# A change to a kernel

A Trainium2 kernel in raw Bass. Each change is traced through the code before it is run; then its result is given, and at the end why.

## The inputs

From the reference program:

~~~python
kernel_name = 'mk_recurrent_d2_jaxref_r8_dbd1b8'
~~~

The reference program's inputs, by name, type and shape:

~~~text
L0_attn_hidden_states: float32 [8, 256, 256]
L0_attn_wq: float32 [256, 256]
L0_attn_bq: float32 [256]
L0_attn_wk: float32 [256, 256]
L0_attn_bk: float32 [256]
L0_attn_wv: float32 [256, 256]
L0_attn_bv: float32 [256]
L0_attn_wo: float32 [256, 256]
L0_attn_bo: float32 [256]
L0_ffn_Wr: float32 [8, 256]
L0_ffn_Wg: float32 [8, 176, 256]
L0_ffn_Wu: float32 [8, 176, 256]
L0_ffn_Wd: float32 [8, 256, 176]
L0_ffn_Wsg: float32 [352, 256]
L0_ffn_Wsu: float32 [352, 256]
L0_ffn_Wsd: float32 [256, 352]
L1_attn_Wq: float32 [2048, 256]
L1_attn_Wk: float32 [2048, 256]
L1_attn_Wv: float32 [2048, 256]
L1_attn_Wg: float32 [2048, 256]
L1_attn_Wo: float32 [256, 2048]
L1_attn_Ws1: float32 [16, 256]
L1_attn_Ws2: float32 [1024, 16]
L1_attn_bs2: float32 [1024]
L1_attn_g_norm_weight: float32 [128]
L1_ffn_rg_w: float32 [16, 256]
L1_ffn_ru_w: float32 [16, 256]
L1_ffn_extra_scale: float32 [16]
L1_ffn_extra_bias: float32 [16]
L1_ffn_Wg: float32 [16, 176, 256]
L1_ffn_Wu: float32 [16, 176, 256]
L1_ffn_Wd: float32 [16, 256, 176]
L1_ffn_Sg: float32 [352, 256]
L1_ffn_Su: float32 [352, 256]
L1_ffn_Sd: float32 [256, 352]
~~~

## The kernel

This version passes the check below. Parts that the changes do not touch are left out, as marked.

~~~python
from contextlib import ExitStack
import numpy as np
import concourse.bass as bass
from concourse import mybir
F32 = mybir.dt.float32
BF16 = mybir.dt.bfloat16
F32R = mybir.dt.float32r
ALU = mybir.AluOpType
ACT = mybir.ActivationFunctionType
AX = mybir.AxisListType
P = 128
BATCH, SEQ, D = 8, 256, 256
TOK = BATCH * SEQ
KC = D // P
TILES = TOK // P
# ... lines 16 to 18 left out
ST = SEQ // P
# ... lines 20 to 29 left out
E1, F1, K1, FS1 = 16, 176, 4, 352
NH1, DK, M = 16, 128, 64
HW = KC * (DK + DK + 2 * DK)
HALF = DK // 2
R1 = 16
SCALE1 = DK ** -0.5
CLAMP = 32.0
PAIR1 = NH1 // 2
RG = 32
RS = 3 * RG
GUW = 2 * F0
EW = KC * GUW + 2 * D
FS_CHUNKS = -(-FS0 // P)
SW = 2 * KC * FS0 + FS_CHUNKS * D
NB0 = TOK * K0 // P + E0 - 1
# ... lines 45 to 51 stand in the diff
W0F = W0Q + 4 * KC * D
W1O = NH1 * HW
WCOLS = W1O + NH1 * D
W0V = W1O
W0S = W0F
assert W0V + HPQ * CT * D <= WCOLS and W0F + E0 * EW <= (NH1 - 2) * HW and E1 * EW <= WCOLS
def w1_head(h):
    return (NH1 - 1 - h) * HW
class Count:
    def __init__(self, sem, per, base=0):
        self.sem, self.per, self.base = sem, per, base
    def at(self, turn, n):
        return turn * self.per + (self.base + n)
def build(nc, A, out, phases=3):
    with ExitStack() as ctx:
        def sb(name, shape, dt=F32):
            return ctx.enter_context(nc.sbuf_tensor(name, shape, dt))
        def sem(name):
            return ctx.enter_context(nc.semaphore(name))
# ... lines 71 to 73 left out
        x_res = sb("x_res", [P, TILES, D])
# ... lines 75 to 98 left out
        room = {"attention": S_AT, "blocks": S_AT, "stay": S_AT, "slots": S_AT, "experts": S_AT, "route1": LEFT}
        used = {"attention": 0, "blocks": 0, "stay": 0, "slots": 0, "experts": 0, "route1": S_AT}
        def carve(loop, *shape, parts=P, dt=F32):
            n = int(np.prod(shape))
            words = n if dt is not BF16 else (n + 1) // 2
            at = used[loop]
            used[loop] += words
            assert used[loop] <= room[loop], (loop, used[loop], room[loop])
            ap = work[0:parts, at:at + words]
            if dt is not F32:
                ap = ap.bitcast(dt)[:, 0:n]
            if len(shape) == 1:
                return ap
            names = "abcd"[:len(shape)]
            return ap.rearrange(f"p ({' '.join(names)}) -> p {' '.join(names)}",
                                **dict(zip(names, shape)))
# ... lines 115 to 122 left out
        class Norm:
            def __init__(self, loop, tiles, banks, shared=False, all_xn=None):
# ... lines 125 to 132 left out
                self.xn_ready = count(loop + "_xn_ready", tiles)
# ... lines 134 to 139 left out
                self.xn = None if all_xn is not None else carve(loop, tiles, D)
                self.xT = carve(loop, KC, tiles * P)
            def xn_of(self, t, c):
                return self.xn[:, c, :] if self.all_xn is None else self.all_xn[:, t * self.T + c, :]
# ... lines 144 to 152 left out
            def dve_scale(self, dve, t, x_now):
                dve.wait_ge(self.rstd_done.sem, self.rstd_done.at(t, 1))
                for c in range(self.T):
                    dve.tensor_scalar(self.xn_of(t, c), x_now(c, 1).rearrange("p a d -> p (a d)"),
                                      self.mean[:, c, 0:1], self.rstd[:, c:c + 1], ALU.subtract, ALU.mult)\
                       .then_inc(self.xn_ready.sem, 1)
# ... lines 159 to 167 left out
            def pe_turn(self, pe, t, kc, banks=None):
                if kc == 0:
                    pe.wait_ge(self.xn_ready.sem, self.xn_ready.at(t, self.T))
# ... lines 171 to 192 left out
        xb = carve("blocks", RINGX, D)
        yb = carve("blocks", RINGY, D)
# ... lines 195 to 201 left out
        XN = carve("stay", TILES, D)
# ... lines 203 to 225 left out
        class Route:
            def __init__(self, name, experts, top, blocks, words, lower, loop, keep, before=None):
                self.E, self.top, self.NB, self.words, self.lower = experts, top, blocks, words, lower
                def signal(what, done):
                    return Count(before.signals[what].sem, 0, done) if before else Count(sem("route_" + what), 0)
                names = "shifted", "exp_done", "mask_ready", "ranked", "rank_read", "slots_ready", "blocks_ready", "scattered"
                self.signals = {n: signal(n, 16 * TILES * K0 if n == "scattered" else 1) for n in names}
                (self.shifted, self.exp_done, self.mask_ready, self.ranked, self.rank_read, self.slots_ready,
                 self.blocks_ready, self.scattered) = self.signals.values()
                self.step_sem, self.steps = (before.step_sem, before.steps) if before else (sem("route_step"), [0])
                E = experts
# ... lines 237 to 239 left out
                self.raised = carve(loop, TILES, E) if top == K1 else None
# ... lines 241 to 246 left out
                self.best, self.first = carve(loop, TILES), carve(loop, TILES)
# ... lines 248 to 252 left out
                self.index = carve(keep, top, TILES, dt=mybir.dt.int32)
# ... lines 254 to 266 left out
            def act_gate(self, act, done):
                act.activation(self.hot, self.logits[:, :, 0:self.E], ACT.Tanh, scale=0.5).then_inc(done, 1)
            def dve_gated(self, dve, done):
                E = self.E
                dve.wait_ge(done, 1)
# ... lines 272 to 280 left out
            def dve_softmax(self, dve):
                dve.wait_ge(self.exp_done.sem, self.exp_done.at(0, 1))
                self.step(dve, dve.tensor_reduce(self.best, self.hot, AX.X, ALU.add))
                self.step(dve, dve.reciprocal(self.first, self.best))
                self.step(dve, dve.tensor_tensor(self.probs, self.hot, self.row(self.first), ALU.mult))
            def dve_select(self, dve, k):
                v = self.left if k else self.probs
                best = self.coef[:, k, :] if self.raised is None else self.best
                first = first_row[:, E1 - self.E:E1].unsqueeze(1).broadcast_to([P, TILES, self.E])
                self.step(dve, dve.tensor_reduce(best, v, AX.X, ALU.max))
                self.step(dve, dve.tensor_tensor(self.hot, v, self.row(best), ALU.is_equal))
                self.step(dve, dve.tensor_tensor(self.hot, self.hot, first, ALU.mult))
                self.step(dve, dve.tensor_reduce(self.first, self.hot, AX.X, ALU.max))
                self.step(dve, dve.tensor_tensor(self.sel[:, k, :, :], self.hot, self.row(self.first), ALU.is_equal))
                if k < self.top - 1:
                    self.step(dve, dve.scalar_tensor_tensor(self.left, self.sel[:, k, :, :], -3.0e38, v, ALU.mult, ALU.add))
                if self.raised is not None:
# ... lines 298 to 307 left out
            def pe_rank(self, pe, bank):
                E = self.E
# ... lines 310 to 317 left out
            def dve_slots_of(self, dve, bank):
                E = self.E
# ... lines 320 to 329 left out
                self.step(dve, dve.tensor_tensor(cube, low, self.blocks.unsqueeze(1).broadcast_to([P, E, E]), ALU.mult))
                self.step(dve, dve.tensor_reduce(self.start, cube, AX.X, ALU.add))
                self.step(dve, dve.tensor_tensor(self.end, self.start, self.blocks, ALU.add))
                self.step(dve, dve.scalar_tensor_tensor(rank, self.start.unsqueeze(1).broadcast_to([P, TILES, E]), float(P),
                                                        rank, ALU.mult, ALU.add))
                for k in range(self.top):
                    self.step(dve, dve.tensor_tensor(self.hot, self.sel[:, k, :, :], rank, ALU.mult))
                    self.step(dve, dve.tensor_reduce(self.at[:, k, :], self.hot, AX.X, ALU.add))
                dve.tensor_copy(self.index, self.at).then_inc(self.slots_ready.sem, 1)
            def dve_owners(self, dve):
                E, NB = self.E, self.NB
                cube = self.cube
                dve.wait_ge(self.slots_ready.sem, self.slots_ready.at(0, 1))
                self.step(dve, dve.tensor_tensor(cube, block_row[:, 0:NB].unsqueeze(2).broadcast_to([P, NB, E]),
                                                 self.end.unsqueeze(1).broadcast_to([P, NB, E]), ALU.is_ge))
                self.step(dve, dve.tensor_reduce(self.owner, cube, AX.X, ALU.add))
                dve.tensor_scalar(self.expert, self.owner, float(E - 1), float(self.words), ALU.min, ALU.mult)\
                   .then_inc(self.blocks_ready.sem, 1)
            def pool_scatter(self, pool, rows, c, k, src):
                pool.indirect_dma_start(out=rows, out_offset=bass.IndirectOffsetOnAxis(ap=self.index[:, k, c:c + 1], axis=0),
                                        in_=src, in_offset=None).then_inc(self.scattered.sem, 16)
            def at_all(self):
                return 16 * TILES * self.top
        route0 = Route("layer0", E0, K0, NB0, EW, lower0, "stay", "stay")
        xg0 = nc.dram_tensor("xg0", (NB0 * P, D), F32, kind="Internal").ap()
        yg0 = nc.dram_tensor("yg0", (NB0 * P, D), F32, kind="Internal").ap()
        experts0 = weights[:, W0F:W0F + E0 * EW]
        shared0 = weights[:, W0SH:W0SH + SW]
        UNITS = NB0 + TILES
        ZERO_PARTS = -(-NB0 // TILES) - (-NB1 // TILES)
        x_turned, x_copied, gu_done, th_ready = sem("x_turned"), sem("x_copied"), sem("gu_done"), sem("th_ready")
        half_step, h_ready, h_turned, hT_copied = sem("half_step"), sem("h_ready"), sem("h_turned"), sem("hT_copied")
        y_done, y_copied = sem("y_done"), sem("y_copied")
        xb_loaded = [sem(f"xb_loaded{n}") for n in range(RINGX)]
        y_stored = [sem(f"y_stored{n}") for n in range(RINGY)]
        yk_loaded = [sem(f"yk_loaded{n}") for n in range(2)]
        h_cleared = sem("h_cleared")
        z_step, z_ready, out_th_ready, z_gated, z_mixed, x1_ready = (
            sem(n) for n in ("z_step", "z_ready", "out_th_ready", "z_gated", "z_mixed", "x1_ready"))
# ... lines 369 to 377 left out
        def head_of(n):
            bb, mt, j, rows = pair_of(n // 2)
            return mt * (NH0 // KC) + rows[n % 2] * HPQ + j
        def pe_queries_keys(pe, t, mt):
# ... lines 382 to 384 left out
            for which, bank, done in ((0, 2 + mt, q_done), (1, 4 + mt, k_done)):
# ... lines 386 to 388 left out
                last.then_inc(done.sem, 1)
        def pe_attention0(pe, t):
# ... lines 391 to 409 left out
            def beside(s):
                if s == 0:
                    if t:
                        pe.wait_ge(s0_ready.sem, s0_ready.at(t - 1, 1))
                    values(0)
                if s == 1:
                    if t:
                        pe.wait_ge(s0_ready.sem, s0_ready.at(t - 1, 2))
                    values(1)
                if s == 3:
                    pe.wait_ge(v_ready.sem, v_ready.at(t, 2 * HPQ))
                    if t == 0:
                        logits(0)
                if t == TURNS - 2 and s == 22:
                    pe.wait_ge(o_copied.sem, o_copied.at(t, 1))
                    route0.pe_rank(pe, 6)
                if t < TURNS - 1:
                    if s == 5:
                        if t == 0:
                            pe.wait_ge(lg0_copied.sem, lg0_copied.at(0, 1))
                        norm0.pe_turn(pe, t + 1, 0, [rows7, rows7])
                    if s == 7:
                        pe.wait_ge(norm0.xT_ready.sem, norm0.xT_ready.at(t + 1, 1))
                        norm0.pe_turn(pe, t + 1, 1, [rows7, rows7])
                    if s == 10:
                        pe.wait_ge(norm0.xT_ready.sem, norm0.xT_ready.at(t + 1, 2))
                        logits(t + 1)
                if t == 0 and s == 12:
                    pe.wait_ge(lg0_copied.sem, lg0_copied.at(1, 1))
                    bias_row()
            def scores(s):
                bb, mt, j, rows = pair_of(s)
# ... lines 442 to 449 left out
                heads = [(2 * (s % 2) + hh, qT[32 * r:32 * r + 32, mt, :], kTm[32 * r:32 * r + 32, j, mt, :])
                         for hh, r in enumerate(rows)]
# ... lines 452 to 469 left out
            def pv(s):
                bb, mt, j, rows = pair_of(s)
# ... lines 472 to 479 left out
                for hh in range(2):
                    pe.wait_ge(probT_ready.sem, probT_ready.at(t, 2 * s + hh + 1))
                    r = 32 * rows[hh]
                    pe.matmul(ps[r:r + 32, 6 + bb, at:at + SEQ], v0[:, j, ST * bb, mt * P + r:mt * P + r + 32],
                              probT[:, s % 2, hh, 0:SEQ], start=j == 0, stop=False, skip_group_check=True)
                for hh in range(2):
                    r = 32 * rows[hh]
# ... lines 487 to 509 left out
            for s in range(SLOTS + LAG + 1):
                if s < SLOTS:
                    scores(s)
                    beside(s)
# ... lines 514 to 583 left out
        def dve_attention0(dve, t):
# ... lines 585 to 612 left out
            def x_next(c, n):
                return x_res[:, (t + 1) * CT + c:(t + 1) * CT + c + n, :]
            def beside(s):
                if t == 0 and s == 13:
                    dve.wait_ge(bias_done0, 1)
                    dve.tensor_tensor(out_bias[:, :], ps[:, 7, D:2 * D], out_bias[:, :], ALU.add).then_inc(bias_ready0, 1)
                if t < TURNS - 1:
                    if s == 1:
                        norm0.dve_stats(dve, t + 1, x_next)
                    if s == 3:
                        norm0.dve_scale(dve, t + 1, x_next)
                if t == TURNS - 2:
                    if s == 13:
                        dve.wait_ge(lg0_copied.sem, lg0_copied.at(t + 1, 1))
                        route0.dve_shift(dve, route0.logits, route0.left)
                    if s == 16:
                        route0.dve_softmax(dve)
                    if s == 17:
                        route0.dve_select(dve, 0)
                    if s == 19:
                        route0.dve_select(dve, 1)
                    if s == 20:
                        route0.dve_mask(dve)
                    if s == 24:
                        route0.dve_slots_of(dve, 6)
                    if s == 27:
                        route0.dve_owners(dve)
# ... lines 640 to 642 left out
            for s in range(SLOTS + LAG):
# ... lines 644 to 653 left out
                beside(s)
# ... lines 655 to 668 left out
        def pe_blocks0(pe):
# ... lines 670 to 674 left out
            def turn_x(n):
                m = n - NB0 - BEHIND
                if n < NB0:
                    pe.wait_ge(xb_loaded[n % RINGX], 16 * (n // RINGX + 1))
# ... lines 679 to 682 left out
                if n < UNITS:
                    src = xb[:, n % RINGX, :] if n < NB0 else XN[:, n - NB0, :]
                    for kc in range(KC):
                        last = pe.transpose(ps[:, n % 2, kc * P:(kc + 1) * P], src[:, kc * P:(kc + 1) * P], ident[:, :])
# ... lines 687 to 765 left out
            for kc in range(KC):
                norm1.pe_turn(pe, 0, kc, [ps[:, 2, 0:SEQ], ps[:, 3, 0:SEQ]])
# ... lines 768 to 775 left out
        def act_blocks0(act):
            def copy_x(n):
# ... lines 778 to 782 left out
                part = slice(0 if n < UNITS else D, D if n < NB0 + BEHIND else 2 * D)
                act.copy(xbT[:, n % 2, part], ps[:, n % 2, part]).then_inc(x_copied, 1)
# ... lines 785 to 790 left out
            def copy_y(b):
                act.wait_ge(y_done, b + 1)
                if b >= RINGY:
                    act.wait_ge(y_stored[b % RINGY], 16 * (b // RINGY))
                act.copy(yb[:, b % RINGY, :], ps[:, 6 + b % 2, 0:D]).then_inc(y_copied, 1)
# ... lines 796 to 799 left out
            def out_tanh(c):
# ... lines 801 to 803 left out
                act.activation(out_thb[:, c % 2, :], zb[:, c % RINGY, :], ACT.Tanh, scale=0.25).then_inc(out_th_ready, 1)
# ... lines 805 to 821 left out
            for kc in range(KC):
                norm1.act_copy(act, 0, kc, [ps[:, 2, 0:SEQ], ps[:, 3, 0:SEQ]])
# ... lines 824 to 829 left out
            route1.act_gate(act, lg1_gated)
        def dve_blocks0(dve):
# ... lines 832 to 849 left out
            def combine(c):
                n = NB0 + c
                z = zb[:, c % RINGY, :]
                dve.wait_ge(y_done, n + 1)
                dve.wait_ge(yk_loaded[c % 2], 32 * (c // 2 + 1))
                if c >= RINGY:
                    dve.wait_ge(x1_ready, c - RINGY + 1)
# ... lines 857 to 861 left out
            def gate_out(c):
                z = zb[:, c % RINGY, :]
                dve.wait_ge(out_th_ready, c + 1)
                dve.scalar_tensor_tensor(z, out_thb[:, c % 2, :], 1.0, z, ALU.add, ALU.mult).then_inc(z_gated, 1)
            def add_out(c):
                xs = x_res[:, c, :]
                dve.wait_ge(z_mixed, c + 1)
                dve.scalar_tensor_tensor(xs, zb[:, c % RINGY, :], 0.25, xs, ALU.mult, ALU.add).then_inc(x1_ready, 1)
            def first_tokens(c, n):
                return x_res[:, c:c + n, :]
            def norm_stats(c):
                dve.wait_ge(x1_ready, c + 1)
                dve.bn_stats(ln_stats[:, c % 2, :], x_res[:, c, :]).then_inc(ln_step, 1)
                dve.wait_ge(ln_step, c + 1)
                dve.bn_aggr(ln_mean[:, c, :], ln_stats[:, c % 2, :]).then_inc(ln_ready, 1)
            def norm_scale(c):
                dve.wait_ge(ln_pow, 2 * c + 2)
                dve.wait_ge(x_turned, min(NB0 + c + 1, UNITS))
                dve.tensor_scalar(XN[:, c, :], x_res[:, c, :], ln_mean[:, c, 0:1], ln_rstd[:, c, 1:2], ALU.subtract, ALU.mult)\
                   .then_inc(xn1_ready, 1)
            def keep_logits(m):
                n = NB0 + BEHIND + m
                dve.wait_ge(lg1_done, m + 1)
                dve.tensor_copy(route1.logits[:, m, :], ps[:, n % 2, 0:2 * E1]).then_inc(lg1_copied, 1)
# ... lines 886 to 890 left out
            for c in range(TILES):
# ... lines 892 to 903 left out
                if c == TILES - 4:
                    norm1.dve_stats(dve, 0, first_tokens)
                if c == TILES - 3:
                    norm1.dve_scale(dve, 0, first_tokens)
# ... lines 908 to 922 left out
        def pool_blocks0(pool):
            def mix(c):
                pool.wait_ge(z_gated, c + 1)
                z = zb[:, c % RINGY, :]
# ... lines 927 to 932 left out
            def fetch(c):
                if c == 0:
                    pool.wait_ge(x_turned, NB0)
                    for n in range(RINGY):
                        pool.wait_ge(y_stored[n], 16 * len(range(n, NB0, RINGY)))
                if c >= 2:
                    pool.wait_ge(z_ready, c - 1)
                for k in range(K0):
                    pool.indirect_dma_start(out=yk[:, c % 2, k, :], out_offset=None, in_=yg0[:, :],
                                            in_offset=bass.IndirectOffsetOnAxis(ap=route0.index[:, k, c:c + 1], axis=0))\
                        .then_inc(yk_loaded[c % 2], 16)
            pool.wait_ge(s0_ready.sem, s0_ready.at(TURNS - 1, 2))
            for c in range(TILES):
                if c == TILES - 3:
                    norm1.pool_all(pool, 0)
# ... lines 948 to 959 left out
        norm1 = Norm("slots", ST, [ps[:, 2, kc * SEQ:(kc + 1) * SEQ] for kc in range(KC)], shared=True)
        assert used["slots"] <= BLOCKS_AT
        s_clip = carve("slots", 2 * SEQ)
        es_both = carve("slots", 2, 2 * SEQ)
        es = es_both[:, :, 0:SEQ].rearrange("p b (c n) -> p b c n", c=ST)
        esT = es_both[:, :, SEQ:2 * SEQ]
        enz = carve("slots", 2, ST, P)
        raw = carve("slots", 2, 2, SEQ)
        rot_s = carve("slots", 2, 2, SEQ)
        qk = carve("slots", 4, 2, SEQ)
        v1 = carve("slots", 4, ST, DK)
        gate = carve("slots", 4, ST, DK)
        aT = carve("slots", 2, BLK)
        w2T = carve("slots", 2, BLK)
        okz = carve("slots", ST, 2, M)
        oks = okp = okz
        qe = carve("slots", ST, P)
        qeT = carve("slots", SEQ)
# ... lines 978 to 983 stand in the diff
        xg1 = nc.dram_tensor("xg1", (NB1 * P, D), F32, kind="Internal").ap()
# ... lines 985 to 990 stand in the diff
        qe_turned, w2_done, o_done = count("qe_turned", PAIR1), count("w2_done", NH1), count("o_done", NH1)
        og_turned, out1_done = count("og_turned", PAIR1), count("out1_done", PAIR1)
        s1_upper, es_ready = count("s1_upper", 1), count("es_ready", PAIR1)
        raw_ready, v1_ready, gate_tanh = count("raw_ready", NH1), count("v1_ready", NH1), count("gate_tanh", NH1)
        okp_ready, qeT_ready, ssq_ready = count("okp_ready", PAIR1), count("qeT_ready", PAIR1), count("ssq_ready", NH1)
        ogT_ready, s1_kept = count("ogT_ready", PAIR1), count("s1_kept", 1)
        s1_ready, s_clipped, enz_ready = count("s1_ready", 1), count("s_clipped", PAIR1), count("enz_ready", PAIR1)
        aT_ready, w2T_ready, rot_s_ready = count("aT_ready", NH1), count("w2T_ready", NH1), count("rot_s_ready", NH1)
        ok_step, oks_ready, sum_step, rs_ready = count("ok_step", 2 * PAIR1), count("oks_ready", PAIR1), count("sum_step", PAIR1), count("rs_ready", PAIR1)
        gate_ready, og_ready = count("gate_ready", NH1), count("og_ready", PAIR1)
        rot_c_ready, qk_ready, qe_ready = count("rot_c_ready", NH1), count("qk_ready", NH1), count("qe_ready", PAIR1)
        rms_step, comb_ready = count("rms_step", 2 * PAIR1), count("comb_ready", PAIR1)
        LAST = PAIR1 - 1
        def w1(h, at, n):
            at += w1_head(h % NH1)
            return weights[:, at:at + n]
        SEQ_END = BATCH - 1
        RANK_BANK = 5
        def steps(pp, part):
            stays = part != "last"
            return stays or pp < LAST, pp >= 0 and (stays or pp <= LAST), pp >= 1
        def slots_over(eng):
            eng.wait_ge(s1_kept.sem, s1_kept.at(SEQ_END, 1))
        def pe_slots(pe, t, part, beside=False):
            xT = norm1.xT
            def slot_rank(turn, bank=0):
                pe.wait_ge(norm1.xT_ready.sem, norm1.xT_ready.at(turn, KC))
# ... lines 1018 to 1020 left out
            def slot_scores(pp):
                if pp % PAIR1 == 0:
                    pe.wait_ge(s1_ready.sem, s1_ready.at(t, pp // PAIR1 + 1))
                if pp:
                    pe.wait_ge(enz_ready.sem, enz_ready.at(t, pp))
                heads = s2_split[:, pp % PAIR1 * P:(pp % PAIR1 + 1) * P]
# ... lines 1027 to 1035 left out
            def queries_keys(h):
                if h % NH1 == 0:
                    pe.wait_ge(norm1.xT_ready.sem, norm1.xT_ready.at(t, KC * (h // NH1 + 1)))
                if h % 2 == 0:
                    pe.wait_ge(w1_loaded[h // 2 % PAIR1], 16)
# ... lines 1041 to 1056 left out
            def causal_blocks(bank, key, query, done):
                pe.matmul(ps[:, bank, 0:SEQ], key[:, 0:P], query[:, 0:SEQ], start=True, stop=True)
                pe.matmul(ps[:, bank, SEQ:BLK], key[:, P:SEQ], query[:, P:SEQ], start=True, stop=True)\
                  .then_inc(done.sem, 1)
# ... lines 1061 to 1064 left out
            def scores1(pp):
# ... lines 1066 to 1069 left out
                for keys, queries, at in ((slice(0, P), slice(0, SEQ), slice(0, SEQ)),
                                          (slice(P, SEQ), slice(P, SEQ), slice(SEQ, BLK))):
                    for half in range(2):
                        for hh in range(2):
                            rows = slice(HALF * hh, HALF * hh + HALF)
                            last = pe.matmul(ps[:, 4 + hh, at], k[rows, half, keys], q[rows, half, queries],
# ... lines 1076 to 1117 left out
            def pair(pp):
                ahead, now, behind = steps(pp, part)
                if pp == LAST and ahead:
                    pe.wait_ge(enz_ready.sem, enz_ready.at(t, PAIR1))
# ... lines 1122 to 1131 left out
                if behind:
                    if beside and pp == LAST + 1:
                        pe.wait_ge(route1.rank_read.sem, route1.rank_read.at(0, 1))
# ... lines 1135 to 1150 left out
                if pp == LAST - 1 and part != "last":
                    pe.wait_ge(rot_s_ready.sem, rot_s_ready.at(t, NH1))
                    norm1.pe_all(pe, t + 1)
                if beside and pp == LAST:
                    route1.pe_rank(pe, 1)
# ... lines 1156 to 1158 left out
            if part == "before":
# ... lines 1160 to 1162 left out
            if part == "first":
# ... lines 1164 to 1171 left out
            for pp in range(1, PAIR1 + 1):
                pair(pp)
        def act_slots(act, t, part, beside=False):
# ... lines 1175 to 1192 left out
            for pp in (-1, 0) if part == "first" else range(1, PAIR1 + 1):
                ahead, now, behind = steps(pp, part)
                if pp == LAST and ahead:
# ... lines 1196 to 1223 left out
                if beside and pp == 2:
                    route1.act_exp(act, route1.probs, 0.5)
                if ahead:
                    gates(2 * pp + 3)
                if pp == LAST - 1 and part != "last":
                    norm1.act_all(act, t + 1)
            if part == "first":
                return
            act.wait_ge(out1_done.sem, out1_done.at(t, PAIR1))
            act.copy(S[:, bass.ds(t * ST, ST), :], ps[:, 7, :].rearrange("p (c d) -> p c d", c=ST)).then_inc(s1_kept.sem, 1)
        def dve_slots(dve, t, x_next, part, beside=None):
# ... lines 1235 to 1246 left out
            def lower_s1(turn, bank=0):
                dve.wait_ge(s1_upper.sem, s1_upper.at(turn, 1))
                rows = slice(2 * RG, RS)
                dve.tensor_tensor(s1_split[rows, :], ps[rows, bank, 0:SEQ], s1_split[rows, :], ALU.subtract).then_inc(s1_ready.sem, 1)
            if part == "first":
# ... lines 1252 to 1260 left out
            for pp in (-1, 0) if part == "first" else range(1, PAIR1 + 1):
                ahead, now, behind = steps(pp, part)
                n = pp + 1
                if pp == LAST and ahead:
# ... lines 1265 to 1284 left out
                                      okmax.rearrange("p c h -> p (c h)").unsqueeze(2).broadcast_to([P, ST * 2, M]), ALU.subtract)\
                       .then_inc(oks_ready.sem, 1)
                if ahead:
                    rotate(2 * n)
                if ahead:
                    gates(2 * n)
                    rotate(2 * n + 1)
                if now:
                    dve.wait_ge(okp_ready.sem, okp_ready.at(t, pp + 1))
                    dve.tensor_reduce(oksum, okp, AX.X, ALU.add).then_inc(sum_step.sem, 1)
                    dve.wait_ge(sum_step.sem, sum_step.at(t, pp + 1))
                    dve.reciprocal(rs, oksum).then_inc(rs_ready.sem, 1)
                if now:
                    keep(2 * pp, w2_done, w2T, keep_w, w2T_ready)
                    keep(2 * pp + 1, w2_done, w2T, keep_w, w2T_ready)
                if ahead:
# ... lines 1301 to 1313 stand in the diff
                if beside is not None:
                    beside(pp)
        def pool_slots(pool, t, part, beside=None):
            def rotate(h):
                pool.wait_ge(raw_ready.sem, raw_ready.at(t, h + 1))
                pool.tensor_tensor(qk[:, h % 4, :, :], raw[:, h % 2, :, :],
                                   rope[:, 0, :].unsqueeze(1).broadcast_to([P, 2, SEQ]), ALU.mult).then_inc(rot_c_ready.sem, 1)
            def rotate_end(h):
                pool.wait_ge(rot_c_ready.sem, rot_c_ready.at(t, h + 1))
                pool.wait_ge(rot_s_ready.sem, rot_s_ready.at(t, h + 1))
                pool.tensor_tensor(qk[:, h % 4, :, :], qk[:, h % 4, :, :], rot_s[:, h % 2, :, :], ALU.add)\
                    .then_inc(qk_ready.sem, 1)
            def rms(pp):
                pool.wait_ge(ssq_ready.sem, ssq_ready.at(t, 2 * pp + 2))
                four = "p c h -> p (c h)"
                pool.tensor_tensor(ms.rearrange(four), ssq.rearrange(four), eps_dk, ALU.add).then_inc(rms_step.sem, 1)
                pool.wait_ge(rms_step.sem, rms_step.at(t, 2 * pp + 1))
                pool.tensor_tensor(rstd1.rearrange(four), ms.rearrange(four), minus_half[:, 0:ST * 2], ALU.pow)\
                    .then_inc(rms_step.sem, 1)
                pool.wait_ge(rms_step.sem, rms_step.at(t, 2 * pp + 2))
                pool.tensor_tensor(comb.rearrange(four), rstd1.rearrange(four), rs.rearrange(four), ALU.mult)\
# ... lines 1335 to 1341 stand in the diff
                if ahead:
                    rotate(2 * pp + 2)
                if now:
                    pool.wait_ge(okp_ready.sem, okp_ready.at(t, pp + 1))
                    pool.tensor_tensor(qe, okp.rearrange("p c h m -> p c (h m)"), enz[:, pp % 2, :, :], ALU.mult)\
                        .then_inc(qe_ready.sem, 1)
                if ahead:
                    rotate_end(2 * pp + 2)
                    rotate(2 * pp + 3)
                    rotate_end(2 * pp + 3)
                if beside is not None:
                    beside(pp)
        x4 = carve("experts", RINGX, D)
        xb4T = carve("experts", 2, D)
        y4 = carve("experts", RINGY, D)
# ... lines 1357 to 1360 left out
        yk4 = carve("experts", 2, K1, D)
        z4 = carve("experts", RINGY, D)
# ... lines 1363 to 1366 left out
        F1_PARTS = PAIR1 + (E1 * EW - W1O + 2 * D - 1) // (2 * D)
        def again(sem, done):
            return Count(sem, 0, done)
# ... lines 1370 to 1372 left out
        x4_loaded = [again(xb_loaded[n], 16 * len(range(n, NB0, RINGX))) for n in range(RINGX)]
        y4_stored = [again(y_stored[n], 16 * len(range(n, NB0, RINGY))) for n in range(RINGY)]
# ... lines 1375 to 1378 left out
        def pe_blocks1(pe):
            offset = {}
            def expert_of(b):
                offset[b] = pe.value_load(route1.expert[0:1, b:b + 1], min_val=0, max_val=(E1 - 1) * EW)
            def turn_x(n):
                pe.wait_ge(x4_loaded[n % RINGX].sem, x4_loaded[n % RINGX].at(0, 16 * (n // RINGX + 1)))
                if n >= 2:
                    pe.wait_ge(x4_copied.sem, x4_copied.at(0, n - 1))
                for kc in range(KC):
                    last = pe.transpose(ps[:, n % 2, kc * P:(kc + 1) * P], x4[:, n % RINGX, kc * P:(kc + 1) * P], ident[:, :])
# ... lines 1389 to 1430 left out
            pe.wait_ge(route1.blocks_ready.sem, route1.blocks_ready.at(0, 1))
            expert_of(0)
            pe.wait_ge(cum_done.sem, cum_done.at(SEQ_END, PAIR1))
# ... lines 1434 to 1460 left out
        def act_blocks1(act):
# ... lines 1462 to 1472 left out
            def copy_y(b):
                act.wait_ge(y4_done.sem, y4_done.at(0, b + 1))
                if b >= RINGY:
                    act.wait_ge(y4_stored[b % RINGY].sem, y4_stored[b % RINGY].at(0, 16 * (b // RINGY)))
                act.copy(y4[:, b % RINGY, :], ps[:, 6 + b % 2, 0:D]).then_inc(y4_copied.sem, 1)
# ... lines 1478 to 1481 left out
            def out_tanh(c):
# ... lines 1483 to 1485 left out
                act.activation(out_th4[:, c % 2, :], z4[:, c % RINGY, :], ACT.Tanh, scale=0.25).then_inc(out_th4_ready.sem, 1)
# ... lines 1487 to 1505 left out
        def dve_blocks1(dve):
# ... lines 1507 to 1524 left out
            def combine(c):
                n = NB1 + c
                z = z4[:, c % RINGY, :]
                dve.wait_ge(y4_done.sem, y4_done.at(0, n + 1))
                dve.wait_ge(yk4_loaded[c % 2].sem, yk4_loaded[c % 2].at(0, 16 * K1 * (c // 2 + 1)))
                dve.scalar_tensor_tensor(z, yk4[:, c % 2, 0, :], route1.coef[:, 0, c:c + 1], ps[:, 6 + n % 2, 0:D],
                                         ALU.mult, ALU.add).then_inc(y4_copied.sem, 1)
                dve.wait_ge(y4_copied.sem, y4_copied.at(0, n + 1))
                for k in range(1, K1):
                    done, at = (z4_step, c * (K1 - 2) + k) if k < K1 - 1 else (z4_ready, c + 1)
                    dve.scalar_tensor_tensor(z, yk4[:, c % 2, k, :], route1.coef[:, k, c:c + 1], z, ALU.mult, ALU.add)\
                       .then_inc(done.sem, 1)
                    if k < K1 - 1:
                        dve.wait_ge(done.sem, done.at(0, at))
            def gate_out(c):
                z = z4[:, c % RINGY, :]
# ... lines 1541 to 1544 left out
            def add_out(c):
                xs = x_res[:, c, :]
                dve.wait_ge(z4_mixed.sem, z4_mixed.at(0, c + 1))
                dve.scalar_tensor_tensor(xs, z4[:, c % RINGY, :], 0.25, xs, ALU.mult, ALU.add).then_inc(x2_ready.sem, 1)
# ... lines 1549 to 1566 left out
        def pool_blocks1(pool):
            def fetch(c):
                if c >= 2:
                    pool.wait_ge(z4_ready.sem, z4_ready.at(0, c - 1))
                for k in range(K1):
                    pool.indirect_dma_start(out=yk4[:, c % 2, k, :], out_offset=None, in_=yg1[:, :],
                                            in_offset=bass.IndirectOffsetOnAxis(ap=route1.index[:, k, c:c + 1], axis=0))\
                        .then_inc(yk4_loaded[c % 2].sem, 16)
            for n in range(RINGY):
                pool.wait_ge(y4_stored[n].sem, y4_stored[n].at(0, 16 * len(range(n, NB1, RINGY))))
# ... lines 1577 to 1588 left out
        w1_loaded = [sem(f"w1_loaded{n}") for n in range(PAIR1)]
# ... lines 1590 to 1593 left out
        def _(sp):
            def load_pair(pp):
                at = w1_head(2 * pp + 1)
                sp.dma_start(weights[:, at:at + 2 * HW], A["w1"][:, at:at + 2 * HW]).then_inc(w1_loaded[pp], 16)
            x_tiles = A["x"].rearrange("b (c p) d -> p (b c) d", p=P)
            sp.dma_start(x_res[:, 0:CT, :], x_tiles[:, 0:CT, :]).then_inc(x_first, 16)
            for dst, name in first_loads:
                sp.dma_start(dst[tuple(slice(None) for _ in dst.shape)], A[name]).then_inc(first_loaded, 16)
            for dst, name in const_loads:
                sp.dma_start(dst[tuple(slice(None) for _ in dst.shape)], A[name]).then_inc(consts_loaded, 16)
            for dst, name in row_loads:
                sp.dma_start(dst, A[name].partition_broadcast(P)).then_inc(consts_loaded, 16)
            sp.dma_start(x_res[:, CT:TILES, :], x_tiles[:, CT:TILES, :]).then_inc(x_loaded, 16)
            load_pair(0)
            sp.dma_start(shared0, A["sh0"]).then_inc(f0_loaded, 16)
            sp.wait_ge(s2_lower, 1)
            sp.wait_ge(bias_done, 6)
            sp.dma_start(experts0, A["f0"]).then_inc(f0_loaded, 16)
            sp.wait_ge(s_zeroed, 1)
            for rows, blocks in ((xg0, NB0), (xg1, NB1)):
                for b0 in range(0, blocks, TILES):
                    b1 = min(b0 + TILES, blocks)
                    sp.dma_start(rows[b0 * P:b1 * P, :].rearrange("(b p) d -> p b d", p=P), S[:, 0:b1 - b0, :])\
                      .then_inc(xg_zeroed, 16)
            def load_block(b):
                if b >= RINGX:
                    sp.wait_ge(x_turned, b - RINGX + 1)
                sp.dma_start(xb[:, b % RINGX, :], xg0[b * P:(b + 1) * P, :]).then_inc(xb_loaded[b % RINGX], 16)
            def store_block(b):
                sp.wait_ge(y_copied, b + 1)
                sp.dma_start(yg0[b * P:(b + 1) * P, :], yb[:, b % RINGY, :]).then_inc(y_stored[b % RINGY], 16)
            sp.wait_ge(prob_turned.sem, prob_turned.at(TURNS - 1, HEADS2))
            sp.wait_ge(route0.scattered.sem, route0.scattered.at(0, route0.at_all()))
            for b in range(RINGX):
                load_block(b)
            for b in range(NB0):
                if b == 2:
                    sp.wait_ge(y_copied, 1)
                    sp.dma_start(weights[:, W1O:WCOLS], A["wo1"]).then_inc(wo1_loaded, 16)
                if b + RINGX < NB0:
                    load_block(b + RINGX)
                if b >= 2:
                    store_block(b - 2)
            store_block(NB0 - 2)
            store_block(NB0 - 1)
            for pp in range(1, PAIR1):
                if w1_head(2 * pp + 1) < W0Q:
                    sp.wait_ge(y_done, UNITS)
                load_pair(pp)
# ... lines 1643 to 1648 stand in the diff
                sp.dma_start(weights[:, a:b], A["f1"][:, a:b]).then_inc(f1_loaded, 16)
            for pp in range(F1_PARTS - PAIR1):
                a, b = W1O + 2 * pp * D, min(W1O + 2 * (pp + 1) * D, E1 * EW)
                sp.wait_ge(out1_done.sem, out1_done.at(SEQ_END, pp + 1))
                sp.dma_start(weights[:, a:b], A["f1"][:, a:b]).then_inc(f1_loaded, 16)
            def load_block(n):
                if n >= RINGX:
                    sp.wait_ge(x4_turned.sem, x4_turned.at(0, n - RINGX + 1))
                src = xg1[n * P:(n + 1) * P, :] if n < NB1 else xn1[(n - NB1) * P:(n - NB1 + 1) * P, :]
                sp.dma_start(x4[:, n % RINGX, :], src).then_inc(x4_loaded[n % RINGX].sem, 16)
            def store_block(b):
                sp.wait_ge(y4_copied.sem, y4_copied.at(0, b + 1))
                sp.dma_start(yg1[b * P:(b + 1) * P, :], y4[:, b % RINGY, :]).then_inc(y4_stored[b % RINGY].sem, 16)
            sp.wait_ge(vg_done.sem, vg_done.at(SEQ_END, NH1))
            sp.wait_ge(xn1_stored, 16 * BATCH)
            sp.wait_ge(route1.scattered.sem, route1.scattered.at(0, route1.at_all()))
            for n in range(RINGX):
                load_block(n)
            slots_over(sp)
            sp.dma_start(shared1, A["sh1"]).then_inc(sh1_loaded, 16)
            for b in range(NB1):
                if b + RINGX < UNITS1:
                    load_block(b + RINGX)
                if b >= 2:
                    store_block(b - 2)
            store_block(NB1 - 2)
            store_block(NB1 - 1)
            x_out = out.rearrange("b (c p) d -> p (b c) d", p=P)
            for c in range(TILES):
                if NB1 + c + RINGX < UNITS1:
                    load_block(NB1 + c + RINGX)
                if c % 2:
                    sp.wait_ge(x2_ready.sem, x2_ready.at(0, c + 1))
                    sp.dma_start(x_out[:, c - 1:c + 1, :], x_res[:, c - 1:c + 1, :]).then_inc(stored, 16)
            sp.wait_ge(stored, 16 * TILES // 2)
        @block.gpsimd
        def _(pool):
# ... lines 1686 to 1692 left out
            rows = slice(RG, 2 * RG)
            pool.tensor_tensor(s2_split[rows, :], weights[rows, W0S:W0S + NH1 * M], s2_split[rows, :], ALU.subtract).then_inc(s2_lower, 1)
            pool.wait_ge(s2_lower, 1)
            pool.memset(S, 0.0).then_inc(s_zeroed, 1)
            pool.memset(ones_b[:, :], 1.0).then_inc(pow_rows, 1)
            for t in range(1, TURNS):
                norm0.pool_all(pool, t)
            pool.wait_ge(xg_zeroed, 16 * ZERO_PARTS)
            pool.wait_ge(route0.slots_ready.sem, route0.slots_ready.at(0, 1))
            for c in range(TILES):
                for k in range(K0):
                    pool.wait_ge(scores_done.sem, scores_done.at(TURNS - 1, 2 * (c * K0 + k) + 1))
                    route0.pool_scatter(pool, xg0[:, :], c, k, XN[:, c, :])
            pool.wait_ge(pv_done.sem, pv_done.at(TURNS - 1, HEADS2))
            pool.wait_ge(prob_turned.sem, prob_turned.at(TURNS - 1, HEADS2))
            pool.memset(h_pad, 0.0).then_inc(h_cleared, 1)
# ... lines 1709 to 1730 stand in the diff
            pool_blocks1(pool)
        @block.vector
        def _(dve):
            dve.wait_ge(x_first, 16)
            norm0.dve_stats(dve, 0, lambda c, n: x_res[:, c:c + n, :])
            dve.wait_ge(first_loaded, 16 * len(first_loads))
            dve.tensor_scalar(bqs[:, :], BQ, HD0 ** -0.5, None, ALU.mult).then_inc(bias_done, 1)
            norm0.dve_scale(dve, 0, lambda c, n: x_res[:, c:c + n, :])
            dve.tensor_copy(ident_b[:, :], ident[:, :]).then_inc(bias_done, 1)
            dve.tensor_copy(bias_wide, BV.unsqueeze(2).broadcast_to([P, KC, P])).then_inc(bias_ready0, 1)
            dve.wait_ge(consts_loaded, NCONST)
            dve.tensor_scalar(g_half[:, :], G_NORM, 0.5 * DK ** 0.5, None, ALU.mult).then_inc(bias_done, 1)
            dve.tensor_copy(causal_b[:, :].rearrange("p (a n) -> p a n", a=2), causal[:, :].unsqueeze(1).broadcast_to([P, 2, P])).then_inc(bias_done, 1)
            dve.tensor_tensor(earlier_b[:, :], keep_w[:, 0:P], ident[:, :], ALU.subtract).then_inc(bias_done, 1)
            dve.memset(s1_split[0:2 * RG, :].bitcast(F32), 1.0).then_inc(bias_done, 1)
# ... lines 1746 to 1751 left out
            dve_slots(dve, 0, None, "first")
            def routing(pp):
                if pp == 1:
                    route1.dve_gated(dve, lg1_gated)
                if pp == 2:
                    route1.dve_softmax(dve)
                    route1.dve_raise(dve, expert_rows[:, 0, :], expert_rows[:, 1, :])
                if 3 <= pp < 3 + K1:
                    route1.dve_select(dve, pp - 3)
                if pp == 2 + K1:
                    route1.dve_mask(dve)
                if pp == LAST:
                    route1.dve_slots_of(dve, 1)
                if pp == LAST + 1:
                    route1.dve_owners(dve)
# ... lines 1767 to 1773 stand in the diff
            act.dma_start(weights[:, W0Q:W0F], A["w0"]).then_inc(w0_loaded, 16)
            norm0.act_all(act, 0)
            act.wait_ge(bias_done, 7)
            act.wait_ge(pow_rows, 5)
            act.wait_ge(consts_loaded, NCONST)
            act.copy(s2_split[:, :], weights[0:RS, W0S:W0S + NH1 * M]).then_inc(s2_upper, 1)
            for t in range(TURNS):
                act_attention0(act, t)
            act_blocks0(act)
            act_slots(act, 0, "first")
            act_slots(act, 0, "middle", True)
            with act.Fori(1, SEQ_END) as t:
                act_slots(act, t, "middle")
            act_slots(act, SEQ_END, "last")
            act_blocks1(act)
        @block.tensor
        def _(pe):
# ... lines 1791 to 1802 left out
            pe_slots(pe, 0, "first")
            pe_slots(pe, 0, "middle", True)
            with pe.Fori(1, SEQ_END) as t:
                pe_slots(pe, t, "middle")
            pe_slots(pe, SEQ_END, "last")
# ... lines 1808 to 1829 left out
def _down(wd, chunks):
    f = wd.shape[-1]
    rows = np.concatenate([np.swapaxes(wd, -1, -2), np.zeros((*wd.shape[:-2], chunks * P - f, D), wd.dtype)], -2)
    return np.moveaxis(rows.reshape(*wd.shape[:-2], chunks, P, D), -2, -3).reshape(*wd.shape[:-2], P, chunks * D)
# ... lines 1834 to 1841 left out
def layout(i):
# ... lines 1843 to 1865 left out
    def halves(w):
        w = w.reshape(PAIR1, 2, P, KC, 2, HALF).transpose(0, 2, 4, 3, 1, 5)
        return w.reshape(PAIR1, P, 2 * KC * DK)
# ... lines 1869 to 1873 left out
def kernel(**inputs):
# ... lines 1875 to 1880 left out
    out = nc.dram_tensor("out_x", (BATCH, SEQ, D), F32, kind="ExternalOutput").ap()
# ... lines 1882 to 1884 left out
~~~

## The check

Each version is built for the chip and then run in the instruction-level simulator with its race detector on. The run must end, and the outputs must be finite and agree with the reference within bounds. A version can fail by a data race, a semaphore race, a deadlock, NaN or inf, wrong values, a read of memory that it has not written, or a refusal by the build. The simulator fills memory that was never written with NaN and refuses most reads of bytes that still belong to an earlier tile. The race detector takes semaphore waits and drains, with what follows from them, as order. Queue order serves between TensorE's matmuls and transposes, except in the row-tile case below; on another engine it does not order a compute instruction's write after an earlier compute instruction's read, whatever the distance. It also counts as data races, when nothing orders them, two engines on one PSUM bank and 32-partition quadrant, reads included; two matmuls from different row tiles of one tiling mode into one bank and quadrant; and two Pool instructions in which different Q7 cores both read or both write the same 16 partitions, the cores being counted from each operand's start partition. A wait on an engine's compute instruction covers its earlier compute instructions. Most reads of SBUF or PSUM bytes last written under another tensor's name are refused, padding included.

## Change 1, to the kernel above

~~~diff
--- before.py
+++ after.py
@@ -45,7 +45,7 @@
 NB1 = TOK * K1 // P + E1 - 1
 BEHIND = 6
 assert F0 == F1 and FS0 == FS1
-RINGX, RINGY = 4, 3
+RINGX, RINGY, RINGS = 4, 3, 4
 HCOLS = FS_CHUNKS * P
 W0SH = 0
 W0Q = W0SH + SW
@@ -978,6 +978,7 @@
         ogT = carve("slots", 2, SEQ)
         okmax, oksum, rs, ssq, ms, rstd1, comb = (carve("slots", ST, 2) for _ in range(7))
         og = carve("slots", 2, ST, DK)
+        xs = carve("slots", RINGS, D)
         assert used["slots"] <= S_AT - 256
         used["keep1"], room["keep1"] = S_AT - 256, S_AT
         route1 = Route("layer1", E1, K1, NB1, EW, lower1, "route1", "keep1", route0)
@@ -985,6 +986,7 @@
         yg1 = nc.dram_tensor("yg1", (NB1 * P, D), F32, kind="Internal").ap()
         xn1 = nc.dram_tensor("xn1", (TOK, D), F32, kind="Internal").ap()
         xn1_stored = sem("xn1_stored")
+        xs_loaded = [sem(f"xs_loaded{n}") for n in range(RINGS)]
         squares = og
         s1_done, s_done, cum_done = count("s1_done", 1), count("s_done", PAIR1), count("cum_done", PAIR1)
         qk_done, vg_done, a_done, ok_done = count("qk_done", NH1), count("vg_done", NH1), count("a_done", NH1), count("ok_done", PAIR1)
@@ -1301,13 +1303,11 @@
                     dve.wait_ge(cum_done.sem, cum_done.at(t, n + 1))
                     dve.reciprocal(enz[:, n % 2, :, :].rearrange("p c n -> p (c n)"), ps[:, 0, SEQ:2 * SEQ])\
                        .then_inc(enz_ready.sem, 1)
-                if part != "first":
+                if part == "middle":
                     if pp == LAST - 3:
                         norm1.dve_stats(dve, t + 1, x_next)
                     if pp == LAST - 2:
                         dve.wait_ge(xn1_stored, 16 * (t + 1))
-                        if beside is None:
-                            dve.wait_ge(route1.scattered.sem, route1.scattered.at(0, 16 * ST * K1 * t))
                         norm1.dve_scale(dve, t + 1, x_next)
                 if ahead:
                     gates(2 * n + 1)
@@ -1335,7 +1335,7 @@
                     .then_inc(comb_ready.sem, 1)
             for pp in (-1, 0) if part == "first" else range(1, PAIR1 + 1):
                 ahead, now, behind = steps(pp, part)
-                if pp == LAST - 2:
+                if pp == LAST - 2 and part == "middle":
                     norm1.pool_all(pool, t + 1)
                 if behind:
                     rms(pp - 1)
@@ -1643,6 +1643,11 @@
             for t in range(BATCH):
                 sp.wait_ge(norm1.xn_ready.sem, norm1.xn_ready.at(t, ST))
                 sp.dma_start(xn1[t * SEQ:(t + 1) * SEQ, :].rearrange("(c p) d -> p c d", p=P), norm1.xn).then_inc(xn1_stored, 16)
+                sp.wait_ge(xn1_stored, 16 * (t + 1))
+                for c in range(ST * t, ST * t + ST):
+                    if c >= RINGS:
+                        sp.wait_ge(route1.scattered.sem, route1.scattered.at(0, 16 * K1 * (c - RINGS + 1)))
+                    sp.dma_start(xs[:, c % RINGS, :], xn1[c * P:(c + 1) * P, :]).then_inc(xs_loaded[c % RINGS], 16)
             for pp in range(PAIR1):
                 a, b = w1_head(2 * pp + 1), w1_head(2 * pp + 1) + 2 * HW
                 sp.wait_ge(vg_done.sem, vg_done.at(SEQ_END, 2 * pp + 2))
@@ -1709,22 +1714,17 @@
             pool_blocks0(pool)
             pool_slots(pool, 0, "first")
             for t in range(BATCH):
-                def scatter_rows(c0, pp, pairs):
-                    if pp not in pairs:
+                def beside(pp):
+                    if t == 0:
                         return
-                    for n in range(ST * K1 // len(pairs)):
-                        j = pairs.index(pp) * (ST * K1 // len(pairs)) + n
-                        c, k = j // K1, j % K1
-                        route1.pool_scatter(pool, xg1[:, :], c0 + c, k, norm1.xn[:, c, :])
-                def beside(pp):
-                    if t and pp == 1:
+                    if t == 1 and pp == 1:
                         pool.wait_ge(route1.slots_ready.sem, route1.slots_ready.at(0, 1))
-                    if t:
-                        scatter_rows(ST * t, pp, (1, 2, 3, 4))
-                    if t == SEQ_END:
-                        if pp == LAST - 1:
-                            pool.wait_ge(norm1.xn_ready.sem, norm1.xn_ready.at(BATCH, ST))
-                        scatter_rows(0, pp, (LAST - 1, LAST))
+                    at, pairs = (t - 1) * PAIR1 + pp - 1, SEQ_END * PAIR1
+                    for n in range(at * TILES * K1 // pairs, (at + 1) * TILES * K1 // pairs):
+                        c, k = n // K1, n % K1
+                        if k == 0:
+                            pool.wait_ge(xs_loaded[c % RINGS], 16 * (c // RINGS + 1))
+                        route1.pool_scatter(pool, xg1[:, :], c, k, xs[:, c % RINGS, :])
                 pool_slots(pool, t, "last" if t == SEQ_END else "middle", beside)
             pool.wait_ge(vg_done.sem, vg_done.at(SEQ_END, NH1))
             pool.memset(h4, 0.0).then_inc(h4_cleared.sem, 1)
@@ -1767,7 +1767,7 @@
             dve_slots(dve, 0, lambda c, n: x_res[:, ST + c:ST + c + n, :], "middle", routing)
             with dve.Fori(1, SEQ_END) as t:
                 dve_slots(dve, t, lambda c, n: x_res[:, bass.ds((t + 1) * ST + c, n), :], "middle")
-            dve_slots(dve, SEQ_END, lambda c, n: x_res[:, c:c + n, :], "last")
+            dve_slots(dve, SEQ_END, None, "last")
             dve_blocks1(dve)
         @block.scalar
         def _(act):
~~~

### Trace

1. Hunks in order.
 - RINGS = 4 is added.
 - `xs = carve("slots", RINGS, D)` takes 4 × 256 fp32 words, 4 KiB per partition, at the end of the "slots" carving.
 - Four semaphores `xs_loaded[n]` are added.
 - DVE: the next-turn norm now runs only for "middle", and the wait on `route1.scattered` goes.
 - Pool: `norm1.pool_all` runs only for "middle".
 - SP: after each `xn1` store it waits for it, then loads two tiles back into `xs`, with a ring wait on `route1.scattered` from c = 4.
 - Pool: `beside` spreads 64 scatters over turns 1 to 7, with source `xs`.
 - DVE's last turn gets `None` as x_next.

2. Constants: TOK = 2048, TILES = 16, ST = 2, K1 = 4, PAIR1 = 8, LAST = 7, BATCH = 8, SEQ_END = 7.

3. Does the last turn still need what it lost? `x_next` is used only in `dve_stats` and `dve_scale`, both now under `part == "middle"`, so `None` is never called. PE and ACT already guard with `part != "last"` at `norm1.pe_all(pe, t + 1)` and `norm1.act_all(act, t + 1)`. The old Pool wait on `xn_ready.at(BATCH, ST)` leaves with the second scatter of tiles 0 and 1. Nothing printed waits for turn 8.

4. Is `norm1.xn` safe without DVE's wait on `scattered`? Scatters no longer read it. Its remaining DMA reader is the `xn1` store, and `dve.wait_ge(xn1_stored, 16 * (t + 1))` stands before `dve_scale` of t+1. Each store waits for its own turn's `xn_ready`, so at that wait only stores 0..t can have counted. That count is exact.

5. Scatter arithmetic: at = (t-1)*8 + pp-1 runs over 0..55, and pairs = 56.
 - t=1: pp=1 gives n=0, pp=2 gives 1, pp=3 gives 2, pp=4 gives 3, pp=5 gives 4, pp=6 gives 5, pp=7 gives 6 and 7, pp=8 gives 8.
 - At = 55, n is 62 and 63.
 All 64 (c, k) occur once. `pool_slots` "first" gets no `beside`, and t = 0 returns at once. The `slots_ready` wait precedes n = 0 and covers `index`.

6. Loads: tile c goes to slot c % 4, semaphore `xs_loaded[c % 4]`, and Pool waits for 16*(c//4+1) at k = 0. Each slot has its own semaphore, and the next load of a slot follows a wait on scatters. The read of `xn1` follows `sp.wait_ge(xn1_stored, 16 * (t + 1))`, so the DRAM bytes have landed. The first read of `xs` is after its first write.

7. Can SP and Pool block each other? Tile 4 needs 4 scatters, issued by turn 1 pp=4 from tile 0, loaded at SP t=0. Pool first wants tile 4 at n=16, at=14, turn 2 pp=7; SP's t=2 trip starts from `xn_ready` turn 2, produced in turn 1 pp=5. Last: tile 15 needs 48 scatters; n=47 falls at at=41, turn 6 pp=2, before `xn_ready` turn 7 of turn 6 pp=5. No cycle appears.

8. Is the ring wait exact? SP writes slot 0 again under `sp.wait_ge(route1.scattered.sem, route1.scattered.at(0, 16 * K1 * (c - RINGS + 1)))`. For c = 4 the threshold is base + 64, meant as "scatters 0..3 are finished". All scatters increment this one semaphore through `.then_inc(self.scattered.sem, 16)`.

9. What may be in flight at that moment? Pool issues n=4 at turn 1 pp=5, needing only `xs_loaded[1]`, met long before; nothing on Pool waits for scatter 3 to complete. Tiles 0..3 are loaded up front, so up to 16 scatters may be issued without regard to this wait. SP reaches it after `xn_ready` of turn 2, around turn 1 pp=5, so scatter 4 and later ones may already count.

10. Does the queue put scatter 3's completion before scatter 4's increments? The Trainium skill's DMA page says that a transfer runs on up to 16 engines that finish independently, each posting +1, and that with two DMAs in flight on one semaphore a threshold can be met before the earlier one has fully landed; it asks for one semaphore per in-flight slot. Thus 64 can be made of, say, 62 increments from scatters 0..3 and two from scatter 4. The wait can be met by different increments.

11. Does another line close it? The former DVE wait used 16*ST*K1*t, placed at pp = 5 when exactly 8*t scatters had been issued (pairs 1..4), so no further scatter could add. In the new code the thresholds are 64, 128, ... with later scatters unheld. At c = 5 the threshold is 128 and n=8 is issued at turn 1 pp=8; the same openness holds. No printed wait closes the gap. The consequence is that the load of tile 4 may overwrite slot 0 while scatter 3 still reads it.

12. Second suspicion: does the early `xs` load meet live "blocks" or "stay" data? SP's loop begins after `sp.wait_ge(y_done, UNITS)` and `xn_ready` turn 0, which comes from `if c == TILES - 3`. The final `combine`, `add_out` and `norm_scale` of tile 15 may still be running, and "slots" shares words of `work` with those carvings. The offsets of "blocks" and "stay" are left out, so which buffer lies under `xs` cannot be fixed. A data race is possible here and would come earlier.

13. Space: growth is 4 KiB; the total cannot be formed, and the assert `used["slots"] <= S_AT - 256` decides. Operands are legal: `xs` is SBUF, sources and destinations are fp32, indirect DMA stays on Pool.

14. Weighing: counts, deadlock and the dropped last norm hold. The fault that printed lines carry is the shared `scattered` semaphore used as a ring credit with later DMAs in flight, present from c = 4 onward. The overlay race of step 12 hangs on hidden offsets and ranks second. The forecast is a failure as a semaphore race at SP's wait on `route1.scattered`.

Verdict before the run: it fails with a semaphore race (chance of passing: 20 in 100).

### Result

The version failed with a semaphore race.

~~~text
SemaphoreRace: SP (I-264) waits for semaphore $149 route_scattered >= 576, which can be met by Pool (I-1266) (incremented it to 528), Pool (I-1287) (incremented it to 544), Pool (I-1308) (incremented it to 560), Pool (I-1329) (incremented it to 576) and also by Pool (I-1287) (incremented it to 544), Pool (I-1308) (incremented it to 560), Pool (I-1329) (incremented it to 576), Pool (I-1355) (incremented it to 592): on hardware the wait may pass after either.
~~~

## Trying a fix

Steps 8 to 11 found it: 576 is base 512 plus 64, and Pool I-1355, at 592, is scatter 4. Pool must await tile c's predecessors before issuing its first scatter. SP also awaits `slots_ready` before loading `xs`, in case step 12's overlay race is there.

~~~diff
--- before.py
+++ after.py
@@ -1645,4 +1645,6 @@
                 sp.dma_start(xn1[t * SEQ:(t + 1) * SEQ, :].rearrange("(c p) d -> p c d", p=P), norm1.xn).then_inc(xn1_stored, 16)
                 sp.wait_ge(xn1_stored, 16 * (t + 1))
+                if t == 0:
+                    sp.wait_ge(route1.slots_ready.sem, route1.slots_ready.at(0, 1))
                 for c in range(ST * t, ST * t + ST):
                     if c >= RINGS:
@@ -1725,4 +1727,5 @@
                         if k == 0:
                             pool.wait_ge(xs_loaded[c % RINGS], 16 * (c // RINGS + 1))
+                            pool.wait_ge(route1.scattered.sem, route1.scattered.at(0, 16 * K1 * c))
                         route1.pool_scatter(pool, xg1[:, :], c, k, xs[:, c % RINGS, :])
                 pool_slots(pool, t, "last" if t == SEQ_END else "middle", beside)
~~~

Pool's wait counts exactly the 4c scatters issued, so increments of tile c follow those that SP's threshold counts. It depends only on Pool's own DMAs and adds no cycle. The `slots_ready` wait stands after store 0, while DVE needs store 1 only in turn 1, so it adds no cycle either. Space and semaphore totals are unchanged. Remaining risks are hidden overlays and a left-out wait or count. Chance of passing: 83 in 100.

The patched version passed the check.

The run confirms that Pool's wait at k = 0 closes the semaphore race; no chip ran it. This cures the fault but adds more order than needed: no scatter of a tile can overlap those of an earlier tile, where only a slot's reuse needed guarding. The `slots_ready` wait delays the first `xs` loads. It rests on left-out offsets, so its need is unproven.

## Why change 1 failed

The deciding rule comes from the Trainium skill's DMA page: the engines of a DMA finish independently, so a running total on one semaphore does not show that the earlier DMAs landed when later ones that it does not count can be in flight beside them.

Before the change, DVE's wait at pp = 5 asked for 8·t scatters, which were all that Pool could issue before that wait passed.

A chip would be exposed too: the load could overwrite rows a scatter still reads, giving wrong rows in `xg1` (not run).

The trace in hindsight. Steps 8 to 10 decided it, and the run bears them out. Recounted and right: the trips 0..55, n = 16 at turn 2, pp = 7, n = 47 at turn 6, pp = 2, and the thresholds of 64 and 128 above the base. One phrase is false: step 3 speaks of a "second scatter of tiles 0 and 1", but the old kernel skipped them at t = 0 and scattered them once, in the last turn, from a second norm. Nothing in the verdict rests on it.

Step 12 rested on left-out offsets: such a data race would have come earlier, as that step says, and the failed run had the loads of tiles 0 to 3 into `xs` behind it without `slots_ready` and reported none; the patched version keeps `xs` in the same place but orders its loads after `slots_ready`, so its pass alone does not show whether the race was there. The space doubt of step 13 is settled, since the patched version built.

To carry over. When the reuse of a DMA buffer waits on a running total, check whether later DMAs on the same semaphore are ordered after that wait, or after the increments that it counts; if they are ordered after neither, the count does not show that the buffer's own DMAs have finished. The patch takes the second way: a later tile's scatters may be issued before SP's wait passes, but only once the counted ones have finished.
